# A change to a kernel

A Trainium2 kernel in Tile for eight cores. Each change is traced through the code before it is run; then its result is given, and at the end why.

## The inputs

From the reference program:

~~~python
kernel_name = 'mk_sandwich_d1_jaxref_r4_ce00f2'
~~~

The reference program's inputs, by name, type and shape, before any split over the cores:

~~~text
L0_attn_x: bfloat16 [8, 1024, 256]
L0_attn_norm_w: bfloat16 [256]
L0_attn_in_proj_w: bfloat16 [3080, 256]
L0_attn_conv_w: bfloat16 [2560, 4]
L0_attn_conv_b: bfloat16 [2560]
L0_attn_dt_bias: bfloat16 [8]
L0_attn_A_log: bfloat16 [8]
L0_attn_D_skip: bfloat16 [8]
L0_attn_gnorm_w: bfloat16 [512]
L0_attn_out_proj_w: bfloat16 [256, 512]
L0_ffn_W_up: bfloat16 [1024, 256]
L0_ffn_W_down: bfloat16 [256, 1024]
L0_ffn_W_q: bfloat16 [512, 256]
L0_ffn_keys: bfloat16 [4, 64, 2, 64]
L0_ffn_down_embed: bfloat16 [1024, 256]
L0_ffn_up_embed: bfloat16 [1024, 256]
~~~

## The kernel

This version passes the check below.

~~~python
from concourse import mybir
import concourse.bass as bass
from concourse.bass_primitives import MemoryType
F32 = mybir.dt.float32
BF = mybir.dt.bfloat16
U32 = mybir.dt.uint32
A = mybir.AluOpType
AF = mybir.ActivationFunctionType
AX = mybir.AxisListType
EPS = 1e-5
def input_shard_spec():
    return {"L0_attn_x": (("core_a", "core_b", "hbm"), None, None)}
def kernel(tc, ins, outs):
    nc = tc.nc
    V, S, P, T = nc.vector, nc.scalar, nc.gpsimd, nc.tensor
    out = outs[0]
    x_in = ins["L0_attn_x"]
    import contextlib
    def merge(*gens):
        live = [[g, n, 0, *(span or (0.0, 1.0))] for g, n, *span in gens]
        while live:
            it = min(live, key=lambda q: q[3] + (q[4] - q[3]) * (q[2] + 0.5) / q[1])
            try:
                next(it[0])
                it[2] += 1
            except StopIteration:
                live.remove(it)
    with contextlib.ExitStack() as es:
        es2 = contextlib.ExitStack()
        cp = es.enter_context(tc.sbuf_pool(name="const", bufs=1))
        pp_ = es.enter_context(tc.psum_pool(name="ps", bufs=2))
        def bank(stream, dtype=F32):
            return pp_.tile([128, 512 if dtype == F32 else 1024], dtype, name="ps" + stream)
        order = {"silu": [], "exp": [], "open": False}
        def behind(ins, earlier):
            for e in earlier:
                tc.add_manual_dep(ins.ins, e.ins.name, mybir.DependencyInfo(mybir.DependencyClass.NoSync, mybir.DependencyReason.DATA))
        def silu(*a, **k):
            order["open"] = False
            ins = S.activation(*a, AF.Silu, **k)
            behind(ins, order["exp"])
            order["silu"].append(ins)
        def exp(*a, **k):
            ins = S.activation(*a, AF.Exp, **k)
            if not order["open"]:
                order["open"] = True
                order["exp"] = []
                order["prev"], order["silu"] = order["silu"], []
            behind(ins, order["prev"])
            order["exp"].append(ins)
        ident = cp.tile([128, 128], BF, name="ident")
        ones = cp.tile([128, 128], BF, name="ones")
        triS = cp.tile([128, 128], BF, name="triS")
        m01 = cp.tile([128, 128], BF, name="m01")
        big = cp.tile([128, 128], BF, name="big")
        mhalf = cp.tile([128, 8], F32, name="mhalf")
        V.memset(ones[:], 1.0)
        V.memset(mhalf[:], -0.5)
        P.affine_select(out=ident[:], in_=ones[:], pattern=[[-1, 128]], compare_op=A.is_equal, fill=0.0, base=0, channel_multiplier=1)
        P.affine_select(out=triS[:], in_=ones[:], pattern=[[-1, 128]], compare_op=A.is_gt, fill=0.0, base=0, channel_multiplier=1)
        P.affine_select(out=m01[:], in_=ones[:], pattern=[[1, 128]], compare_op=A.is_ge, fill=0.0, base=0, channel_multiplier=-1)
        V.memset(big[:], 0.0)
        P.affine_select(out=big[:], in_=big[:], pattern=[[1, 128]], compare_op=A.is_ge, fill=-30000.0, base=0, channel_multiplier=-1)
        warm = bank("D")
        for _ in range(14):
            T.matmul(warm[:].rearrange("p (h l) -> p h l", h=4), ones[:], ones[:].unsqueeze(1).to_broadcast([128, 4, 128]), start=True, stop=True)
        xb = cp.tile([128, 8, 256], BF, name="xb")
        winT = cp.tile([128, 2, 3080], BF, name="winT")
        wupT = cp.tile([128, 2, 1024], BF, name="wupT")
        deT = cp.tile([128, 2, 1024], BF, name="deT")
        wqkT = cp.tile([128, 2, 512], BF, name="wqkT")
        wdT = cp.tile([128, 8, 256], BF, name="wdT")
        ue = cp.tile([128, 8, 256], BF, name="ue")
        woT = cp.tile([128, 4, 256], BF, name="woT")
        d8 = cp.tile([128, 8], BF, name="d8")
        dtb = cp.tile([128, 8], BF, name="dtb")
        alog = cp.tile([128, 8], BF, name="alog")
        dsk32 = cp.tile([128, 4], F32, name="dsk32")
        par = cp.tile([128, 106], BF, name="par")
        par32 = cp.tile([128, 26], F32, name="par32")
        cb32, nw32, gw32 = par32[:, 0:20], par32[:, 20:22], par32[:, 22:26]
        ws = es2.enter_context(tc.sbuf_pool(name="work", bufs=2))
        sm = es2.enter_context(tc.sbuf_pool(name="small", bufs=2))
        t2 = es2.enter_context(tc.sbuf_pool(name="t2", bufs=2))
        xcp = es2.enter_context(tc.sbuf_pool(name="xcp", bufs=3))
        stg_cm = tc.sbuf_pool(name="stg", bufs=1)
        stg = stg_cm.__enter__()
        def t2k(name):
            return t2.tile([128, 8, 128], BF, name=name)
        w_in = ins["L0_attn_in_proj_w"]
        win = stg.tile([128, 24, 256], BF, name="win")
        wdt = stg.tile([8, 256], BF, name="wdt")
        parA = stg.tile([20, 512], BF, name="parA")
        parB = cp.tile([128, 128], BF, name="parB")
        V.memset(parB[:], 0.0)
        x_v = x_in[0].rearrange("(c p) d -> p c d", p=128)
        def load_win(eng, j0, j1):
            eng.dma_start(out=win[:, j0:j1, :], in_=w_in[j0 * 128:j1 * 128, :].rearrange("(j p) d -> p j d", p=128))
        nc.sync.dma_start(out=xb[:, 0:2, :], in_=x_v[:, 0:2, :])
        nc.sync.dma_start(out=xb[:, 2:8, :], in_=x_v[:, 2:8, :])
        nc.scalar.dma_start(out=wdt[:], in_=w_in[3072:3080, :])
        nc.scalar.dma_start(out=parB[20:22, :], in_=ins["L0_attn_norm_w"][:].rearrange("(j p) -> j p", p=128))
        nc.scalar.dma_start(out=parA[:], in_=ins["L0_attn_conv_w"][:, :].rearrange("(j p) k -> j (p k)", p=128))
        load_win(nc.sync, 4, 8)
        load_win(nc.sync, 8, 12)
        load_win(nc.sync, 16, 20)
        nc.scalar.dma_start(out=parB[0:20, :], in_=ins["L0_attn_conv_b"][:].rearrange("(j p) -> j p", p=128))
        nc.scalar.dma_start(out=parB[22:26, :], in_=ins["L0_attn_gnorm_w"][:].rearrange("(j p) -> j p", p=128))
        load_win(nc.sync, 12, 16)
        load_win(nc.sync, 20, 24)
        nc.scalar.dma_start(out=dtb[:], in_=ins["L0_attn_dt_bias"][:].partition_broadcast(128))
        nc.scalar.dma_start(out=alog[:], in_=ins["L0_attn_A_log"][:].partition_broadcast(128))
        load_win(nc.sync, 0, 4)
        nc.scalar.dma_start(out=d8[:], in_=ins["L0_attn_D_skip"][:].partition_broadcast(128))
        wo = stg.tile([128, 2, 512], BF, name="wo")
        wup = stg.tile([128, 8, 256], BF, name="wup")
        de = stg.tile([128, 8, 256], BF, name="de")
        wd = stg.tile([128, 2, 1024], BF, name="wd")
        wq = stg.tile([128, 4, 256], BF, name="wq")
        kk = stg.tile([64, 2, 4, 64], BF, name="kk")
        nc.sync.dma_start(out=wo[:], in_=ins["L0_attn_out_proj_w"][:, :].rearrange("(j p) d -> p j d", p=128))
        nc.sync.dma_start(out=wq[:], in_=ins["L0_ffn_W_q"][:, :].rearrange("(j p) d -> p j d", p=128))
        for pp in range(2):
            nc.sync.dma_start(out=kk[:, pp], in_=ins["L0_ffn_keys"][:, :, pp, :].rearrange("h k n -> k h n"))
        nc.sync.dma_start(out=wup[:], in_=ins["L0_ffn_W_up"][:, :].rearrange("(j p) d -> p j d", p=128))
        nc.sync.dma_start(out=de[:], in_=ins["L0_ffn_down_embed"][:, :].rearrange("(j p) d -> p j d", p=128))
        nc.sync.dma_start(out=ue[:], in_=ins["L0_ffn_up_embed"][:, :].rearrange("(j p) d -> p j d", p=128))
        nc.sync.dma_start(out=wd[:], in_=ins["L0_ffn_W_down"][:, :].rearrange("(j p) d -> p j d", p=128))
        uT = cp.tile([128, 2, 1024], BF, name="uT")
        mv = cp.tile([128, 8, 2], F32, name="mv")
        pin = cp.tile([128, 2, 8], F32, name="pin")
        pout = cp.tile([128, 2, 8], F32, name="pout")
        rr, rstd = pout[:, 0, :], pout[:, 1, :]
        irs = cp.tile([128, 8], F32, name="irs")
        rs2 = cp.tile([128, 8], F32, name="rs2")
        def ln_group(c0, c1):
            for c in range(c0, c1):
                st = sm.tile([128, 6], F32, name="st")
                V.bn_stats(st[:], xb[:, c, :])
                V.bn_aggr(mv[:, c, :], st[:])
            V.tensor_scalar(pin[:, 0, c0:c1], mv[:, c0:c1, 1], 1.0 + EPS, EPS * EPS, op0=A.mult, op1=A.add)
            P.tensor_tensor(pout[:, 0, c0:c1], pin[:, 0, c0:c1], mhalf[:, c0:c1], op=A.pow)
            V.tensor_scalar(pin[:, 1, c0:c1], mv[:, c0:c1, 1], EPS, None, op0=A.add)
        def u_chunk(c):
            ut = sm.tile([128, 256], BF, name="hb")
            V.tensor_scalar(ut[:], xb[:, c, :], mv[:, c, 0:1], rr[:, c:c + 1], op0=A.subtract, op1=A.mult)
            pt = bank("B", BF)
            for k in range(2):
                T.transpose(pt[:, k * 128:(k + 1) * 128], ut[:, k * 128:(k + 1) * 128], ident[:])
            V.tensor_copy(uT[:, :, c * 128:(c + 1) * 128], pt[:, 0:256].rearrange("p (k t) -> p k t", k=2))
        ln_group(0, 2)
        pt = bank("C", BF)
        av = parA[:].rearrange("j (p k) -> j p k", k=4)
        for k in range(4):
            T.transpose(pt[:, k * 20:(k + 1) * 20], av[:, :, k], ident[0:20, 0:20])
        T.transpose(pt[:, 80:106], parB[0:26, :], ident[0:26, 0:26])
        V.tensor_copy(par[:], pt[:, 0:106])
        V.tensor_copy(par32[:], pt[:, 80:106])
        cwv = par[:, 0:80].rearrange("p (k j) -> p j k", k=4)
        pt = bank("C", BF)
        for k in range(2):
            T.transpose(pt[:, k * 8:(k + 1) * 8], wdt[:, k * 128:(k + 1) * 128], ident[0:8, 0:8])
        for k in range(2):
            V.tensor_scalar(winT[:, k, 3072:3080], pt[:, k * 8:(k + 1) * 8], nw32[:, k:k + 1], None, op0=A.mult)
        def prep_in(g):
            for k in range(2):
                pt = bank("D", BF)
                for j in range(4):
                    T.transpose(pt[:, j * 128:(j + 1) * 128], win[:, g * 4 + j, k * 128:(k + 1) * 128], ident[:])
                S.activation(winT[:, k, g * 512:(g + 1) * 512], pt[:, 0:512], AF.Copy, scale=nw32[:, k:k + 1])
        u_chunk(0)
        u_chunk(1)
        diag = cp.tile([128, 20, 4, 128], BF, name="diag")
        diagD = cp.tile([128, 4, 128], BF, name="diagD")
        last_pow = []
        def prep_diag(eng, j):
            ins = eng.tensor_tensor(diag[:, j], ident[:].unsqueeze(1).to_broadcast([128, 4, 128]), cwv[:, j, :].unsqueeze(2).to_broadcast([128, 4, 128]), op=A.mult)
            if eng is P:
                behind(ins, last_pow)
        nA = cp.tile([128, 8], F32, name="nA")
        xr = cp.tile([128, 8, 8], F32, name="xr")
        ab = cp.tile([128, 64], F32, name="ab")
        ee = cp.tile([128, 64], F32, name="ee")
        uu = cp.tile([128, 64], F32, name="uu")
        dd = cp.tile([128, 64], F32, name="dd")
        lu = cp.tile([128, 64], F32, name="lu")
        rc = cp.tile([128, 64], F32, name="rc")
        z0 = cp.tile([128, 64], F32, name="z0")
        dt = cp.tile([128, 8, 8], F32, name="dt")
        abf = cp.tile([128, 8, 8], BF, name="abf")
        wgt = cp.tile([128, 8, 8], F32, name="wgt")
        def prep_u():
            ln_group(2, 8)
            last_pow.append(P.tensor_tensor(rstd, pin[:, 1, :], mhalf[:], op=A.pow))
            for c in range(2, 8):
                u_chunk(c)
            pdt = bank("B")
            for c in range(8):
                for k in range(2):
                    T.matmul(pdt[:, c * 8:(c + 1) * 8], uT[:, k, c * 128:(c + 1) * 128], winT[:, k, 3072:3080], start=(k == 0), stop=(k == 1))
            exp(nA[:], alog[:])
            V.tensor_tensor(xr[:], pdt[:, 0:64].rearrange("p (c h) -> p c h", c=8), dtb[:].unsqueeze(1).to_broadcast([128, 8, 8]), op=A.add)
            xrf = xr[:].rearrange("p c h -> p (c h)")
            V.tensor_scalar(ab[:], xrf, -1.0, None, op0=A.mult)
            V.tensor_tensor(ab[:], ab[:], xrf, op=A.min)
            exp(ee[:], ab[:])
        dl_all = cp.tile([128, 8, 8], F32, name="dl_all")
        ebd = es.enter_context(tc.tile_pool(name="dram", bufs=1, space=MemoryType.DRAM)).tile([64, 128], BF, name="ebd")
        def load_eb(c):
            eb = t2k("eb")
            exps[("eb", c)] = eb
            nc.sync.dma_start(out=eb[:].rearrange("p h l -> p (h l)"), in_=ebd[c * 8:(c + 1) * 8, :].rearrange("h l -> (h l)").partition_broadcast(128))
        def prep_dt():
            xrf = xr[:].rearrange("p c h -> p (c h)")
            V.tensor_scalar(uu[:], ee[:], 2.0, None, op0=A.add)
            V.reciprocal(rc[:], uu[:])
            V.tensor_tensor(lu[:], ee[:], rc[:], op=A.mult)
            V.tensor_tensor(dd[:], lu[:], lu[:], op=A.mult)
            V.tensor_scalar(z0[:], dd[:], 1.0 / 17, None, op0=A.mult)
            yield
            for kk_ in range(7, 0, -1):
                V.scalar_tensor_tensor(z0[:], z0[:], 1.0 / (2 * kk_ + 1), dd[:], op0=A.add, op1=A.mult)
                if kk_ % 2:
                    yield
            V.scalar_tensor_tensor(lu[:], z0[:], 1.0, lu[:], op0=A.add, op1=A.mult)
            V.tensor_scalar(lu[:], lu[:], 2.0, None, op0=A.mult)
            dtf = dt[:].rearrange("p c h -> p (c h)")
            V.tensor_scalar(ab[:], xrf, 0.0, None, op0=A.max)
            V.tensor_tensor(dtf, lu[:], ab[:], op=A.add)
            V.tensor_scalar(nA[:], nA[:], -1.0, None, op0=A.mult)
            V.tensor_tensor(abf[:], dt[:], nA[:].unsqueeze(1).to_broadcast([128, 8, 8]), op=A.mult)
            make_R(0)
            make_R(1)
            V.tensor_tensor(rs2[:], rstd, rstd, op=A.mult)
            V.reciprocal(irs[:], rstd)
            for e in range(2):
                V.tensor_copy(dsk32[e * 64:(e + 1) * 64, :], d8[e * 64:(e + 1) * 64, :].rearrange("p (r e) -> p r e", e=2)[:, :, e])
            for r in range(4):
                P.tensor_scalar(diagD[:, r, :], ident[:], dsk32[:, r:r + 1], None, op0=A.mult)
            yield
        def prep_w():
            pw = bank("B")
            T.matmul(pw[:, 0:64], triS[:], abf[:].rearrange("p c h -> p (c h)"), start=True, stop=True)
            exp(ee[:], pw[:, 0:64])
            V.tensor_tensor(wgt[:].rearrange("p c h -> p (c h)"), ee[:], dt[:].rearrange("p c h -> p (c h)"), op=A.mult)
            pc = bank("B")
            af = abf[:].rearrange("p c h -> p (c h)")
            T.matmul(pc[0:64, 0:128], af, m01[:], start=True, stop=True)
            T.matmul(pc[:, 128:192], ones[:], af, start=True, stop=True)
            ebT = cp.tile([64, 128], BF, name="ebT")
            exp(ebT[:], pc[0:64, 0:128])
            exp(dl_all[:].rearrange("p c h -> p (c h)"), pc[:, 128:192])
            nc.sync.dma_start(out=ebd[:], in_=ebT[:])
            stage_E(0, "B")
            stage_E(1, "B")
            load_eb(1)
        def prep_ffn():
            for jj in range(4):
                pt = bank("C", BF)
                for i in range(2):
                    T.transpose(pt[:, i * 128:(i + 1) * 128], wo[:, i, jj * 128:(jj + 1) * 128], ident[:])
                S.activation(woT[:, jj, :], pt[:, 0:256], AF.Copy, scale=gw32[:, jj:jj + 1])
                yield
            kbd = stg.tile([128, 4, 128], BF, name="kbd")
            P.memset(kbd[:], 0.0)
            pt = bank("C", BF)
            for q in range(4):
                pp, hp = q // 2, q % 2
                T.transpose(pt[:, q * 64:(q + 1) * 64], kk[:, pp, hp * 2:hp * 2 + 2, :].rearrange("k h n -> k (h n)"), ident[0:64, 0:64])
            for e in range(2):
                V.tensor_copy(kbd[e * 64:(e + 1) * 64, :, e * 64:(e + 1) * 64], pt[e * 64:(e + 1) * 64, 0:256].rearrange("p (q k) -> p q k", q=4))
            yield
            for k in range(2):
                pq = bank("C")
                for q in range(4):
                    T.matmul(pq[:, q * 128:(q + 1) * 128], wq[:, q, k * 128:(k + 1) * 128], kbd[:, q, :], start=True, stop=True)
                V.tensor_copy(wqkT[:, k, :], pq[:])
            yield
            for src, dst in ((wup, wupT), (de, deT)):
                for k in range(2):
                    pt = bank("C", BF)
                    for j in range(8):
                        T.transpose(pt[:, j * 128:(j + 1) * 128], src[:, j, k * 128:(k + 1) * 128], ident[:])
                    V.tensor_copy(dst[:, k, :], pt[:])
                    yield
            for jj in range(2):
                pt = bank("C", BF)
                for j in range(4):
                    for i in range(2):
                        T.transpose(pt[:, (j * 2 + i) * 128:(j * 2 + i + 1) * 128], wd[:, i, (jj * 4 + j) * 128:(jj * 4 + j + 1) * 128], ident[:])
                V.tensor_copy(wdT[:, jj * 4:(jj + 1) * 4, :], pt[:].rearrange("p (j d) -> p j d", j=4))
                yield
        halo = cp.tile([128, 2, 20, 3], BF, name="halo")
        H = cp.tile([128, 8, 64], F32, name="H")
        NHP = 2
        hpads = [cp.tile([128, 8, 128], BF, name=f"hpad{i}") for i in range(NHP)]
        xpads = [cp.tile([128, 8, 128], BF, name=f"xpad{i}") for i in range(NHP)]
        def padded(t):
            b = t[:, 0, 0:64]
            return bass.AP(b.tensor, b.offset, [list(b.ap[0]), [256, 4], [192, 2], [1, 64]])
        for t in hpads + xpads:
            V.memset(t[:], 0.0)
        x1 = cp.tile([128, 8, 256], F32, name="x1")
        mine = cp.tile([128, 8, 256], BF, name="mine")
        bufs = {}
        TILES = [0, 1, 2, 3] + [j for h in range(8) for j in (4 + h, 12 + h)]
        turn = [0]
        def stage_A(c0, m):
            n = 128 * m
            g = 512 // n
            sl = slice(c0 * 128, c0 * 128 + n)
            zs = ws.tile([128, 4, 256], BF, name="zs")
            xT = ws.tile([128, 4, 256], BF, name="xT")
            BC = ws.tile([128, 8, 2, 256], BF, name="BC")
            for i in range(m):
                q = slice(i * 128, (i + 1) * 128)
                bufs[c0 + i] = (zs[:, :, q], xT[:, :, q], BC[:, :, 0, q], BC[:, :, 1, q])
            pp = turn[0]
            turn[0] = 1 - pp
            def inproj(cols):
                ps = bank("A")
                for e, col in enumerate(cols):
                    for k in range(2):
                        T.matmul(ps[:, e * n:(e + 1) * n], winT[:, k, col:col + 128], uT[:, k, sl], start=(k == 0), stop=(k == 1))
                return ps
            def conv(i, xc):
                pc = bank("A")
                for e in range(g):
                    j = TILES[i + e]
                    o = pc[:, e * n:(e + 1) * n]
                    if m == 1:
                        T.matmul(o, parB[:], ident[:, j:j + 1].to_broadcast([128, 128]), start=True, stop=False)
                    for k in range(4):
                        T.matmul(o, diag[:, j, k, :], xc[:, e, k:k + n], start=(m > 1 and k == 0), stop=(k == 3))
                if m == 1:
                    dst = xT[:, :, 0:n] if i == 0 else BC[:, (i - 4) // 2:(i - 4) // 2 + 2, :, 0:n].rearrange("p h b t -> p (h b) t")
                    silu(dst, pc[:].rearrange("p (e t) -> p e t", e=4))
                else:
                    for e in range(g):
                        j = TILES[i + e]
                        dst = xT[:, j, :] if j < 4 else BC[:, (j - 4) % 8, (j - 4) // 8, :]
                        silu(dst, pc[:, e * n:(e + 1) * n], bias=cb32[:, j:j + 1])
            prev = None
            for i in range(0, 20, g):
                if c0 == 0 and i in (0, 4, 12):
                    for q in {0: (1,), 4: (2, 4), 12: (3, 5)}[i]:
                        prep_in(q)
                ps = inproj([512 + j * 128 for j in TILES[i:i + g]])
                xc = xcp.tile([128, 524], BF, name="xc")
                xc = xc[:, 0:g * (n + 3)].rearrange("p (e t) -> p e t", e=g)
                if c0 == 0:
                    P.memset(xc[:, :, 0:3], 0.0)
                else:
                    P.tensor_copy(xc[:, :, 0:3], halo[:, pp, i:i + g])
                pv = ps[:].rearrange("p (e t) -> p e t", e=g)
                S.activation(xc[:, :, 3:n + 3], pv, AF.Copy)
                if c0 + m < 8:
                    V.tensor_copy(halo[:, 1 - pp, i:i + g], pv[:, :, n - 3:n])
                if c0 == 0:
                    for e in range(g):
                        prep_diag(V if e % 2 == 0 or i < 1 else P, TILES[i + e])
                if prev is not None:
                    conv(*prev)
                prev = (i, xc)
                yield
            conv(*prev)
            yield
            if c0 == 0:
                prep_in(0)
            for q in range(0, 4, g):
                ps = inproj([(q + e) * 128 for e in range(g)])
                silu(zs[:, q:q + g, 0:n], ps[:].rearrange("p (e t) -> p e t", e=g))
                yield
        exps = {}
        def make_R(c):
            R = t2k("R")
            P.tensor_tensor(R[:], m01[:].unsqueeze(1).to_broadcast([128, 8, 128]), abf[:, c, :].unsqueeze(2).to_broadcast([128, 8, 128]), op=A.mult)
            exps[("R", c)] = R
        def stage_E(c, stream="C"):
            R = exps[("R", c)]
            dec = t2k("dec")
            exps[c] = dec
            for hh in range(2):
                hs = slice(hh * 4, hh * 4 + 4)
                ps = bank(stream)
                T.matmul(ps[:], triS[:], R[:, hs, :].rearrange("p h l -> p (h l)"), start=True, stop=False)
                T.matmul(ps[:].rearrange("p (h l) -> p h l", h=4), ident[:], big[:].unsqueeze(1).to_broadcast([128, 4, 128]), start=False, stop=True)
                exp(dec[:, hs, :], ps[:].rearrange("p (h l) -> p h l", h=4))
        def stage_B(c):
            zs, xT, BT, CT = bufs[c]
            dec, dl, eb = exps[c], dl_all[:, c, :], exps.get(("eb", c))
            if 1 <= c < 7:
                load_eb(c + 1)
            yz = ws.tile([128, 4, 128], BF, name="yz")
            sq = ws.tile([128, 4, 128], BF, name="sq")
            bufs[("y", c)] = (yz, sq)
            if 0 < c < 7:
                P.tensor_tensor(H[:], H[:], dl.unsqueeze(2).to_broadcast([128, 8, 64]), op=A.mult)
            px = bank("B", BF)
            for r in range(4):
                T.transpose(px[:, r * 128:(r + 1) * 128], xT[:, r, :], ident[:])
            xpad = xpads[c % NHP]
            xw = sm.tile([128, 8, 64], BF, name="xw")
            pxv = px[:, 0:512].rearrange("p (h q) -> p h q", h=8)
            V.tensor_tensor(padded(xpad), px[:, 0:512].rearrange("p (r e q) -> p r e q", r=4, e=2), dt[:, c, :].rearrange("p (r e) -> p r e", e=2).unsqueeze(3).to_broadcast([128, 4, 2, 64]), op=A.mult)
            V.tensor_tensor(xw[:], pxv, wgt[:, c, :].unsqueeze(2).to_broadcast([128, 8, 64]), op=A.mult)
            yield
            pb = bank("B", BF)
            for h in range(8):
                T.transpose(pb[:, h * 128:(h + 1) * 128], BT[:, h, :], ident[:])
            bt = t2k("bt")
            S.activation(bt[:].rearrange("p h g -> p (h g)"), pb[:], AF.Copy)
            yield
            sdt = t2k("sdt")
            ce = t2k("ce")
            for hh in range(2):
                hs = slice(hh * 4, hh * 4 + 4)
                ps = bank("B")
                for h in range(hh * 4, hh * 4 + 4):
                    T.matmul(ps[:, (h % 4) * 128:(h % 4 + 1) * 128], BT[:, h, :], CT[:, h, :], start=True, stop=True)
                V.tensor_tensor(sdt[:, hs, :], ps[:].rearrange("p (h l) -> p h l", h=4), dec[:, hs, :], op=A.mult)
                yield
            if c > 0:
                P.tensor_tensor(ce[:], CT, eb[:], op=A.mult)
            yield
            if c < 7:
                pS = bank("B")
                for h in range(8):
                    T.matmul(pS[:, h * 64:(h + 1) * 64], bt[:, h, :], xw[:, h, :], start=True, stop=True)
                pSv = pS[:].rearrange("p (h q) -> p h q", h=8)
                if c > 0:
                    V.tensor_tensor(H[:], H[:], pSv, op=A.add)
                else:
                    V.tensor_copy(H[:], pSv)
                P.tensor_copy(padded(hpads[(c + 1) % NHP]), H[:].rearrange("p (r e) q -> p r e q", e=2))
                yield
            hpad = hpads[c % NHP]
            py = bank("B")
            for r in range(4):
                o = py[:, r * 128:(r + 1) * 128]
                T.matmul(o, diagD[:, r, :], xT[:, r, :], start=True, stop=False)
                for h in (2 * r, 2 * r + 1):
                    last = (h == 2 * r + 1) and c == 0
                    T.matmul(o, xpad[:, h, :], sdt[:, h, :], start=False, stop=last)
                if c > 0:
                    for h in (2 * r, 2 * r + 1):
                        T.matmul(o, hpad[:, h, :], ce[:, h, :], start=False, stop=(h == 2 * r + 1))
            V.tensor_tensor(yz[:], py[:].rearrange("p (r l) -> p r l", r=4), zs[:], op=A.mult)
            P.tensor_tensor(sq[:], yz[:], yz[:], op=A.mult)
            yield
        def rsqrt_of(src, scale, name):
            z = sm.tile([128, 1], F32, name=name + "z")
            t = sm.tile([128, 1], F32, name=name + "t")
            y = sm.tile([128, 1], F32, name=name + "y")
            V.tensor_scalar(z[:], src, -0.5 * scale, -0.5 * EPS, op0=A.mult, op1=A.add)
            V.tensor_scalar(y[:].bitcast(U32), z[:].bitcast(U32), -0.5, 2667010527.0, op0=A.mult, op1=A.add)
            for _ in range(2):
                V.scalar_tensor_tensor(t[:], y[:], z[:], y[:], op0=A.mult, op1=A.mult)
                V.scalar_tensor_tensor(y[:], t[:], 1.5, y[:], op0=A.add, op1=A.mult)
            return y
        def ln_stats(src, name, scale=1.0, scale_ap=None):
            st = sm.tile([128, 6], F32, name="st")
            m2 = sm.tile([128, 2], F32, name=name + "m")
            V.bn_stats(st[:], src)
            V.bn_aggr(m2[:], st[:])
            var = m2[:, 1:2]
            if scale_ap is not None:
                V.tensor_tensor(var, var, scale_ap, op=A.mult)
            return m2, rsqrt_of(var, scale, name)
        dpool = []
        def stage_C(c):
            yz, sq = bufs[("y", c)]
            hT = ws.tile([128, 2, 128], BF, name="hT")
            po = bank("C")
            for j in range(4):
                T.matmul(po[:, 256:257], sq[:, j, :], ones[:, 0:1], start=(j == 0), stop=(j == 3))
            for j in range(4):
                T.matmul(po[:, 0:256], yz[:, j, :], woT[:, j, :], start=(j == 0), stop=(j == 3))
            rg = rsqrt_of(po[:, 256:257], 1.0 / 512, "g")
            yield
            v = sm.tile([128, 256], F32, name="v")
            V.tensor_tensor(rg[:], rg[:], irs[:, c:c + 1], op=A.mult)
            V.scalar_tensor_tensor(v[:], po[:, 0:256], rg[:], xb[:, c, :], op0=A.mult, op1=A.add)
            m2, rs = ln_stats(v[:], "a", scale_ap=rs2[:, c:c + 1])
            yield
            V.tensor_tensor(rs[:], rs[:], rstd[:, c:c + 1], op=A.mult)
            v2 = sm.tile([128, 256], F32, name="v2")
            V.tensor_scalar(v2[:], v[:], m2[:, 0:1], rs[:], op0=A.subtract, op1=A.mult)
            V.tensor_tensor(x1[:, c, :], v2[:], xb[:, c, :], op=A.add)
            m2, rs = ln_stats(x1[:, c, :], "b")
            yield
            hb = sm.tile([128, 256], BF, name="hb")
            V.tensor_scalar(hb[:], x1[:, c, :], m2[:, 0:1], rs[:], op0=A.subtract, op1=A.mult)
            pt = bank("C", BF)
            for k in range(2):
                T.transpose(pt[:, k * 128:(k + 1) * 128], hb[:, k * 128:(k + 1) * 128], ident[:])
            V.tensor_copy(hT[:], pt[:, 0:256].rearrange("p (k t) -> p k t", k=2))
            bufs[("h", c)] = hT
            yield
        def stage_K(c):
            hT = bufs[("h", c)]
            fp, tk, dq = dpool
            psim = bank("C")
            for k in range(2):
                T.matmul(psim[:], hT[:, k, :], wqkT[:, k, :], start=(k == 0), stop=(k == 1))
            pv = psim[:].rearrange("p (g k) -> p g k", g=8)
            t8 = tk.tile([128, 8, 8], F32, name="t8")
            for g in range(8):
                V.max(t8[:, g, :], pv[:, g, :])
            ed = dq.tile([128, 8, 64], F32, name="ed")
            V.tensor_tensor(ed[:], pv, t8[:, :, 0:1].to_broadcast([128, 8, 64]), op=A.subtract)
            te8 = tk.tile([128, 8, 8], F32, name="te8")
            V.tensor_tensor(te8[:], t8[:], t8[:, :, 0:1].to_broadcast([128, 8, 8]), op=A.subtract)
            ix = tk.tile([128, 4, 8], U32, name="ix")
            for h in range(4):
                V.max_index(ix[:, h, :], t8[:, h, :], pv[:, h, :])
            exp(te8[:], te8[:])
            exp(ed[:], ed[:])
            if c + 3 < 8:
                stage_E(c + 3)
            yield
            cand = tk.tile([128, 4, 8, 8], F32, name="cand")
            V.tensor_tensor(cand[:], te8[:, 0:4, :].unsqueeze(3).to_broadcast([128, 4, 8, 8]), te8[:, 4:8, :].unsqueeze(2).to_broadcast([128, 4, 8, 8]), op=A.mult)
            te = tk.tile([128, 4, 8], F32, name="te")
            for h in range(4):
                V.max(te[:, h, :], cand[:, h, :, :].rearrange("p i j -> p (i j)"))
            zz = tk.tile([128, 4], F32, name="zz")
            V.tensor_reduce(out=zz[:], in_=te[:], axis=AX.X, op=A.add)
            rz = tk.tile([128, 4], F32, name="rz")
            V.reciprocal(rz[:], zz[:])
            fl = tk.tile([128, 4, 8], F32, name="fl")
            V.tensor_scalar(fl[:], ix[:], 15.5, None, op0=A.is_ge)
            V.tensor_tensor(fl[:], fl[:], rz[:].unsqueeze(2).to_broadcast([128, 4, 8]), op=A.mult)
            pc = tk.tile([128, 4, 64], F32, name="pc")
            cf = cand[:].rearrange("p h i j -> p h (i j)")
            V.tensor_tensor(pc[:], cf, te[:, :, 7:8].to_broadcast([128, 4, 64]), op=A.is_ge)
            P.tensor_tensor(pc[:], pc[:], cf, op=A.mult)
            pcv = pc[:].rearrange("p h (i j) -> p (h i) j", j=8)
            P.tensor_tensor(pcv, pcv, fl[:].rearrange("p h i -> p (h i)").unsqueeze(2).to_broadcast([128, 32, 8]), op=A.mult)
            yield
            aT = dq.tile([128, 8, 128], BF, name="aT")
            for n in range(2):
                ps = bank("C")
                for j in range(4):
                    for k in range(2):
                        T.matmul(ps[:, j * 128:(j + 1) * 128], wupT[:, k, (n * 4 + j) * 128:(n * 4 + j + 1) * 128], hT[:, k, :], start=(k == 0), stop=(k == 1))
                silu(aT[:, n * 4:(n + 1) * 4, :], ps[:].rearrange("p (j t) -> p j t", j=4))
                yield
            dot = dq.tile([128, 1024], BF, name="dot")
            dlast = tk.tile([128, 1], F32, name="dlast")
            for n in range(2):
                pd = bank("C")
                for k in range(2):
                    T.matmul(pd[:], hT[:, k, :], deT[:, k, n * 512:(n + 1) * 512], start=(k == 0), stop=(k == 1))
                S.activation(dot[:, n * 512:(n + 1) * 512], pd[:], AF.Copy)
                if n == 1:
                    V.tensor_copy(dlast[:], pd[:, 511:512])
                yield
            bufs[("d", c)] = (ed, te, rz, fl, pc, aT, dot, dlast)
        def stage_D(c):
            ed, te, rz, fl, pc, aT, dot, dlast = bufs[("d", c)]
            fp, tk, dq = dpool
            us = []
            for h in range(4):
                eg = fp.tile([128, 16, 64], F32, name="eg")
                for q in (slice(0, 8), slice(8, 16)):
                    P.tensor_tensor(eg[:, q, :], ed[:, h, q].unsqueeze(2).to_broadcast([128, 8, 64]), ed[:, 4 + h, :].unsqueeze(1).to_broadcast([128, 8, 64]), op=A.mult)
                egf = eg[:].rearrange("p a b -> p (a b)")
                pg = dq.tile([128, 1024], BF, name="pg")
                V.scalar_tensor_tensor(pg[:], egf, te[:, h, 7:8], egf, op0=A.is_ge, op1=A.mult)
                V.tensor_tensor(pg[:], pg[:], dot[:], op=A.mult)
                u = dq.tile([128, 1024], BF, name="u", bufs=5)
                silu(u[:], pg[:], scale=rz[:, h:h + 1])
                us.append(u)
                if h == 0:
                    wl = sm.tile([128, 1], F32, name="wl")
                    scr = sm.tile([128, 256], BF, name="scr")
                    silu(scr[:], pc[:].rearrange("p h q -> p (h q)"), scale=dlast[:], accum_out=wl[:])
                yield
            V.tensor_tensor(us[3][:, 1023:1024], us[3][:, 1023:1024], wl[:], op=A.add)
            WT = dq.tile([128, 8, 128], BF, name="WT")
            for n in range(2):
                pw_ = bank("D")
                for j in range(4):
                    for h in range(4):
                        T.matmul(pw_[:, j * 128:(j + 1) * 128], us[h][:, (n * 4 + j) * 128:(n * 4 + j + 1) * 128], ident[:], start=(h == 0), stop=(h == 3))
                S.activation(WT[:, n * 4:(n + 1) * 4, :], pw_[:].rearrange("p (j t) -> p j t", j=4), AF.Copy)
                yield
            pf = bank("D")
            for j in range(8):
                T.matmul(pf[:, 0:256], aT[:, j, :], wdT[:, j, :], start=(j == 0), stop=False)
            for j in range(8):
                T.matmul(pf[:, 0:256], WT[:, j, :], ue[:, j, :], start=False, stop=(j == 7))
            m2, rs = ln_stats(pf[:, 0:256], "f")
            yield
            v3 = sm.tile([128, 256], F32, name="v3")
            nm = sm.tile([128, 1], F32, name="fn")
            V.tensor_scalar(nm[:], m2[:, 0:1], rs[:], -1.0, op0=A.mult, op1=A.mult)
            S.activation(v3[:], pf[:, 0:256], AF.Identity, bias=nm[:], scale=rs[:])
            V.tensor_tensor(mine[:, c, :], v3[:], x1[:, c, :], op=A.add)
            yield
        def gather(c):
            every = evp.tile([128, 8, 256], BF, name="every")
            with tc.collective(replica_groups=[list(range(8))], shared_outs=[every[:]], sems=1) as cc:
                (recv,) = cc.sems
                inc = cc.remote_dma_broadcast_einops(every[:], mine[:, c, :], remote_sem=recv, repeat="R p f -> S p R f")
                cc.wait_inc(recv, inc, acquire=[every[:]])
            nc.sync.dma_start(out=out[:, c * 128:(c + 1) * 128, :].rearrange("r p d -> p r d"), in_=every[:])
        def halves(g, n):
            for _ in range(n):
                try:
                    next(g)
                except StopIteration:
                    return
                yield
        NA, NB, NC, NK, ND = 7, 7, 4, 6, 8
        gf = prep_ffn()
        prep_u()
        merge((stage_A(0, 1), NA), (prep_dt(), 6), (halves(gf, 4), 4))
        prep_w()
        a1, a2, a4, a6 = stage_A(1, 1), stage_A(2, 2), stage_A(4, 2), stage_A(6, 2)
        A_PLAN = {0: ((a1, 7), (a2, 3)), 1: ((a2, 11),), 2: ((a4, 7),), 3: ((a4, 7),), 4: ((a6, 7),), 5: ((a6, 7),)}
        for k in range(11):
            gens = []
            if k == 2:
                stg_cm.__exit__(None, None, None)
                dpool.append(es2.enter_context(tc.sbuf_pool(name="ffn", bufs=2, reuse_waits="tile")))
                dpool.append(es2.enter_context(tc.sbuf_pool(name="topk", bufs=2, reuse_waits="tile")))
                dpool.append(es2.enter_context(tc.sbuf_pool(name="dq", bufs=2, reuse_waits="tile")))
                evp = es2.enter_context(tc.sbuf_pool(name="every", bufs=2, reuse_waits="tile"))
            if k + 1 < 8 and k >= 1:
                make_R(k + 1)
            if k < 8:
                gens.append((stage_B(k), NB))
            if 1 <= k <= 8:
                gens.append((stage_C(k - 1), NC))
            if 2 <= k <= 9:
                gens.append((stage_K(k - 2), NK))
            if k >= 3:
                gens.append((stage_D(k - 3), ND))
            for ga, units in A_PLAN.get(k, ()):
                gens.append((halves(ga, units), units))
            if k < 2:
                gens.append((halves(gf, 4), 4))
            merge(*gens)
            if k == 1:
                stage_E(2)
            if k >= 4:
                gather(k - 4)
        gather(7)
        es2.close()
~~~

## The check

Each version is built for the chip and then run in the instruction-level simulator with its race detector on. The run must end, and the outputs must be finite and agree with the reference within bounds. A version can fail by a data race, a semaphore race, a deadlock, NaN or inf, wrong values, a read of memory that it has not written, or a refusal by the build. The simulator fills memory that was never written with NaN and refuses most reads of bytes that still belong to an earlier tile. Tile gives a tile its slot at its first write; tiles of one tag take their slots in the order in which the code first writes them, while other ready work may be reordered; a deadlock over slots is found when the kernel is built.

## Change 1, to the kernel above

~~~diff
--- before.py
+++ after.py
@@ -188,7 +188,6 @@
         z0 = cp.tile([128, 64], F32, name="z0")
         dt = cp.tile([128, 8, 8], F32, name="dt")
         abf = cp.tile([128, 8, 8], BF, name="abf")
-        wgt = cp.tile([128, 8, 8], F32, name="wgt")
         def prep_u():
             ln_group(2, 8)
             last_pow.append(P.tensor_tensor(rstd, pin[:, 1, :], mhalf[:], op=A.pow))
@@ -242,7 +241,6 @@
             pw = bank("B")
             T.matmul(pw[:, 0:64], triS[:], abf[:].rearrange("p c h -> p (c h)"), start=True, stop=True)
             exp(ee[:], pw[:, 0:64])
-            V.tensor_tensor(wgt[:].rearrange("p c h -> p (c h)"), ee[:], dt[:].rearrange("p c h -> p (c h)"), op=A.mult)
             pc = bank("B")
             af = abf[:].rearrange("p c h -> p (c h)")
             T.matmul(pc[0:64, 0:128], af, m01[:], start=True, stop=True)
@@ -401,9 +399,8 @@
                 T.transpose(px[:, r * 128:(r + 1) * 128], xT[:, r, :], ident[:])
             xpad = xpads[c % NHP]
             xw = sm.tile([128, 8, 64], BF, name="xw")
-            pxv = px[:, 0:512].rearrange("p (h q) -> p h q", h=8)
             V.tensor_tensor(padded(xpad), px[:, 0:512].rearrange("p (r e q) -> p r e q", r=4, e=2), dt[:, c, :].rearrange("p (r e) -> p r e", e=2).unsqueeze(3).to_broadcast([128, 4, 2, 64]), op=A.mult)
-            V.tensor_tensor(xw[:], pxv, wgt[:, c, :].unsqueeze(2).to_broadcast([128, 8, 64]), op=A.mult)
+            P.tensor_tensor(xw[:].rearrange("p (r e) q -> p r e q", e=2), padded(xpad), ee[:, c * 8:(c + 1) * 8].rearrange("p (r e) -> p r e", e=2).unsqueeze(3).to_broadcast([128, 4, 2, 64]), op=A.mult)
             yield
             pb = bank("B", BF)
             for h in range(8):
@@ -429,7 +426,9 @@
                     T.matmul(pS[:, h * 64:(h + 1) * 64], bt[:, h, :], xw[:, h, :], start=True, stop=True)
                 pSv = pS[:].rearrange("p (h q) -> p h q", h=8)
                 if c > 0:
-                    V.tensor_tensor(H[:], H[:], pSv, op=A.add)
+                    Sn = sm.tile([128, 8, 64], F32, name="Sn", bufs=1)
+                    S.activation(Sn[:], pSv, AF.Copy)
+                    P.tensor_tensor(H[:], H[:], Sn[:], op=A.add)
                 else:
                     V.tensor_copy(H[:], pSv)
                 P.tensor_copy(padded(hpads[(c + 1) % NHP]), H[:].rearrange("p (r e) q -> p r e q", e=2))
@@ -446,7 +445,7 @@
                     for h in (2 * r, 2 * r + 1):
                         T.matmul(o, hpad[:, h, :], ce[:, h, :], start=False, stop=(h == 2 * r + 1))
             V.tensor_tensor(yz[:], py[:].rearrange("p (r l) -> p r l", r=4), zs[:], op=A.mult)
-            P.tensor_tensor(sq[:], yz[:], yz[:], op=A.mult)
+            S.activation(sq[:], yz[:], AF.Square)
             yield
         def rsqrt_of(src, scale, name):
             z = sm.tile([128, 1], F32, name=name + "z")
@@ -499,7 +498,7 @@
             yield
         def stage_K(c):
             hT = bufs[("h", c)]
-            fp, tk, dq = dpool
+            fp, tk, dq, evp = dpool
             psim = bank("C")
             for k in range(2):
                 T.matmul(psim[:], hT[:, k, :], wqkT[:, k, :], start=(k == 0), stop=(k == 1))
@@ -559,7 +558,7 @@
             bufs[("d", c)] = (ed, te, rz, fl, pc, aT, dot, dlast)
         def stage_D(c):
             ed, te, rz, fl, pc, aT, dot, dlast = bufs[("d", c)]
-            fp, tk, dq = dpool
+            fp, tk, dq, evp = dpool
             us = []
             for h in range(4):
                 eg = fp.tile([128, 16, 64], F32, name="eg")
@@ -597,10 +596,10 @@
             nm = sm.tile([128, 1], F32, name="fn")
             V.tensor_scalar(nm[:], m2[:, 0:1], rs[:], -1.0, op0=A.mult, op1=A.mult)
             S.activation(v3[:], pf[:, 0:256], AF.Identity, bias=nm[:], scale=rs[:])
-            V.tensor_tensor(mine[:, c, :], v3[:], x1[:, c, :], op=A.add)
+            (P if c < 7 else V).tensor_tensor(mine[:, c, :], v3[:], x1[:, c, :], op=A.add)
             yield
         def gather(c):
-            every = evp.tile([128, 8, 256], BF, name="every")
+            every = dpool[3].tile([128, 8, 256], BF, name="every")
             with tc.collective(replica_groups=[list(range(8))], shared_outs=[every[:]], sems=1) as cc:
                 (recv,) = cc.sems
                 inc = cc.remote_dma_broadcast_einops(every[:], mine[:, c, :], remote_sem=recv, repeat="R p f -> S p R f")
@@ -613,39 +612,32 @@
                 except StopIteration:
                     return
                 yield
+        TB, TC, TK, TD = 0.9, 1.75, 2.5, 3.5
         NA, NB, NC, NK, ND = 7, 7, 4, 6, 8
         gf = prep_ffn()
         prep_u()
         merge((stage_A(0, 1), NA), (prep_dt(), 6), (halves(gf, 4), 4))
         prep_w()
-        a1, a2, a4, a6 = stage_A(1, 1), stage_A(2, 2), stage_A(4, 2), stage_A(6, 2)
-        A_PLAN = {0: ((a1, 7), (a2, 3)), 1: ((a2, 11),), 2: ((a4, 7),), 3: ((a4, 7),), 4: ((a6, 7),), 5: ((a6, 7),)}
-        for k in range(11):
-            gens = []
-            if k == 2:
-                stg_cm.__exit__(None, None, None)
-                dpool.append(es2.enter_context(tc.sbuf_pool(name="ffn", bufs=2, reuse_waits="tile")))
-                dpool.append(es2.enter_context(tc.sbuf_pool(name="topk", bufs=2, reuse_waits="tile")))
-                dpool.append(es2.enter_context(tc.sbuf_pool(name="dq", bufs=2, reuse_waits="tile")))
-                evp = es2.enter_context(tc.sbuf_pool(name="every", bufs=2, reuse_waits="tile"))
-            if k + 1 < 8 and k >= 1:
-                make_R(k + 1)
-            if k < 8:
-                gens.append((stage_B(k), NB))
-            if 1 <= k <= 8:
-                gens.append((stage_C(k - 1), NC))
-            if 2 <= k <= 9:
-                gens.append((stage_K(k - 2), NK))
-            if k >= 3:
-                gens.append((stage_D(k - 3), ND))
-            for ga, units in A_PLAN.get(k, ()):
-                gens.append((halves(ga, units), units))
-            if k < 2:
-                gens.append((halves(gf, 4), 4))
-            merge(*gens)
-            if k == 1:
-                stage_E(2)
-            if k >= 4:
-                gather(k - 4)
-        gather(7)
+        def open_pools():
+            stg_cm.__exit__(None, None, None)
+            for nm in ("ffn", "topk", "dq", "every"):
+                dpool.append(es2.enter_context(tc.sbuf_pool(name=nm, bufs=2, reuse_waits="tile")))
+            yield
+        def once(f, *a):
+            f(*a)
+            yield
+        plan = [(gf, 8, 0.0, 1.2), (open_pools(), 1, 1.3, 1.31), (once(make_R, 2), 1, 0.3, 0.31), (once(stage_E, 2), 1, 0.95, 0.96)]
+        for c in range(8):
+            if 1 <= c < 4:
+                plan.append((stage_A(c, 1), NA, c - 1.0, c + 0.0))
+            elif c in (4, 6):
+                plan.append((stage_A(c, 2), 13, c - 1.3, c + 0.0))
+            plan.append((stage_B(c), NB, c + 0.0, c + TB))
+            plan.append((stage_C(c), NC, c + TB, c + TC))
+            if 3 <= c:
+                plan.append((once(make_R, c), 1, c - 3 + TB, c - 3 + TB + 0.01))
+            plan.append((stage_K(c), NK, c + TC, c + TK))
+            plan.append((stage_D(c), ND, c + TK, c + TD))
+            plan.append((once(gather, c), 1, c + TD + 0.3, c + TD + 0.31))
+        merge(*plan)
         es2.close()
~~~

### Trace

1. The hunks, in order.
 - `wgt` (const, 256 B) and its multiply in `prep_w` go.
 - `stage_B`: `xw` is made on P from `padded(xpad)` and `ee`.
 - `H` update for c > 0: PSUM goes through new tag `Sn` (pool `small`, bufs=1, 2048 B), then a P add. `sq` becomes a ScalarE Square.
 - `dpool` gains a fourth pool, unpacked as `evp`, and `gather` uses `dpool[3]`. `mine` is written on P for c < 7.
 - The k loop becomes one `merge(*plan)` over fractional spans. Stage A is now split 1,1,1,1,2,2, and pool opening is a generator.

2. `xw`. `padded` gives steps 256/192/1 with counts 4/2/64, so head 2r is at 256r and head 2r+1 at 256r+192. V writes that same pattern just before. The output view is [128,4,2,64], as is the `ee` broadcast. `ee` last changes at `exp(ee[:], pw[:, 0:64])` in `prep_w`, so it holds the decay for every B. The result is bf16(px·dt)·ee where it was px·(dt·ee), one extra bf16 rounding. All operands are in SBUF, legal for P. No reference to `wgt` or `pxv` remains.

3. `Sn`. ScalarE reads PSUM and writes SBUF, and P then adds SBUF to SBUF, so P never touches PSUM. With bufs=1 the next write comes one B later, after its single reader. Order is by tracked dependencies. `sq` and `mine` are SBUF too, and the `mine` writer differs by c only.

4. Does A(4) read a halo before A(3) wrote it? A(3,1) spans 2.0 to 3.0 in 7 units with keys 2.071, 2.214, 2.357, 2.5, 2.643, 2.786, 2.929. Its halo writes for i=0..16 are the first five, done at 2.643. A(4,2) has keys 2.75, 2.85, and so on. `turn` flips when each starts, so A(4) reads the half that A(3) wrote. Closed by 2.643 < 2.75.

5. Slots of `zs`, `xT`, `BC` (2 each). A(4) first writes `xT` at its conv, key 2.85, and needs A(2)'s slot. B(2) spans 2.0 to 2.9, and its seventh piece is at 2+0.9·6.5/7 = 2.836, before 2.85. A(2) writes at 1.214 against B(0)'s end 0.836, and A(3) at 2.214 against 1.836. A(6) writes at 4.85, with A(3)'s slot free since 3.836. A(4) ends at 3.95 and A(6) at 5.95, before B(4) at 4.064 and B(6) at 6.064. `xc` has three slots with at most three live at the overlap.

6. `bufs[("d", c)]` is set after K's sixth yield, on its seventh `next`. That key is c+1.75+0.75·6.5/6 = c+2.5625. D's first key is c+2.5+0.5/8 = c+2.5625, a tie. All numbers are exact in binary, and `min` takes the earlier list entry. K(c) is appended before D(c), so the dictionary entry exists. No KeyError.

7. `R` and `dec`.
 - R2 at 0.305, R3 at 0.905, E(2) at 0.955.
 - E(3) sits in K(0) at 1.8125, R4 at 1.905, E(4) at 2.8125. Each R is made before its E, and two slots suffice.
 - dec3 at 1.8125 reuses dec0's or dec1's slot, last read in B(1) at 1.45.
 - `eb`: B(2) loads eb3 at 2.064, and eb1 was read at 1.58.

8. `hT` is written at c+1.644 and read until c+2.4375; the next one in that slot comes at c+3.644. `ed`(c+2) is written at c+3.81, after D(c) at c+3.44. `yz` is read by C at c+1.006 and reused at c+2.836. In bank C, `po` stays live from c+1.006 to c+1.219 while two K tiles of c−1 pass through the other bank, each read in its own piece. Gather(c) at c+3.805 follows D's `mine` at c+3.4375. No slot cycle appears. The `behind` edges all point to earlier traced instructions.

9. Opening the pools. `gf` has 12 pieces, 4 used earlier and 8 left over 0 to 1.2; the last key is 1.125 and its end 1.275. `open_pools` runs at 1.305, and K(0) first uses `dpool` at 1.8125. `stg` is still the last pool opened when it exits.

10. Space after opening, bytes per partition, small tiles rounded to 32.
 - const: large tiles 85024 (xb 4096, winT 12320, wupT 4096, deT 4096, wqkT 2048, wdT 4096, ue 4096, woT 2048, uT 4096, diag 20480, diagD 1024, H 2048, four pads 8192, x1 8192, mine 4096). The masks add 1280, parB 256, seven [128,64] scratch 1792, xr/dt/dl_all/ebT 1024, and the rest about 1184. Total 90560.
 - work: (2048+2048+8192+1024+1024+512)·2 = 29696.
 - small: 5696·2 = 11392, plus `Sn` 2048 = 13440.
 - t2: 6·2048·2 = 24576. xcp: 1056·3 = 3168.
 - ffn 8192, topk 3040·2 = 6080, dq 5·2048·2 + 5·2048 = 30720, every 8192.
 Sum: 90560+29696+13440+24576+3168 = 161440, plus 53184 = 214624.

11. The Trainium skill (SBUF page) states 224 KiB active less 16 KiB of DMA descriptor scratch, about 208 KiB usable, which is 212992 B. The sum exceeds that by 1632. Without any rounding it is 213420, still 428 over. Does the same count agree with the passing code? There `wgt` adds 256 and `Sn` is absent: 214624 − 2048 + 256 = 212832, which fits with 160 bytes to spare. The count is consistent, and the net growth of 1792 crosses the limit.

12. Before opening, `stg` (32256) on 161440 gives 193696, which fits. The overflow therefore concerns the `ffn`/`topk`/`dq`/`every` set, beside which `small` stays open until `es2.close()`.

13. Weighing: the schedule, halo, slots and operands all close, some narrowly (2.836 against 2.85, and the exact tie). The fault that remains is space, certain on every schedule if the usable size is 208 KiB; the "about" in that figure is the main doubt. The forecast is that the build refuses for lack of SBUF.

Verdict before the run: the build refuses it (chance of passing: 29 in 100).

### Result

The version was refused by the build.

~~~text
ValueError: Not enough space for pool "every" with 8 kb per partition, max_allocated=0 in MemoryType.SB. There was 6.25 kb per partition left
Pool allocated at kernel.py:703
~~~

## Trying a fix

Steps 10 to 12 found it: pool "every" asks for 8 kb, 6.25 kb is left, so 1792 bytes are missing, exactly `Sn` less `wgt`. The repair must free that much; setup-only scratch in `const` can move to `stg`, which closes first.

~~~diff
--- before.py
+++ after.py
@@ -179,12 +179,12 @@
                 behind(ins, last_pow)
         nA = cp.tile([128, 8], F32, name="nA")
-        xr = cp.tile([128, 8, 8], F32, name="xr")
-        ab = cp.tile([128, 64], F32, name="ab")
+        xr = stg.tile([128, 8, 8], F32, name="xr")
+        ab = stg.tile([128, 64], F32, name="ab")
         ee = cp.tile([128, 64], F32, name="ee")
-        uu = cp.tile([128, 64], F32, name="uu")
-        dd = cp.tile([128, 64], F32, name="dd")
-        lu = cp.tile([128, 64], F32, name="lu")
-        rc = cp.tile([128, 64], F32, name="rc")
-        z0 = cp.tile([128, 64], F32, name="z0")
+        uu = stg.tile([128, 64], F32, name="uu")
+        dd = stg.tile([128, 64], F32, name="dd")
+        lu = stg.tile([128, 64], F32, name="lu")
+        rc = stg.tile([128, 64], F32, name="rc")
+        z0 = stg.tile([128, 64], F32, name="z0")
         dt = cp.tile([128, 8, 8], F32, name="dt")
         abf = cp.tile([128, 8, 8], BF, name="abf")
@@ -246,5 +246,5 @@
             T.matmul(pc[0:64, 0:128], af, m01[:], start=True, stop=True)
             T.matmul(pc[:, 128:192], ones[:], af, start=True, stop=True)
-            ebT = cp.tile([64, 128], BF, name="ebT")
+            ebT = stg.tile([64, 128], BF, name="ebT")
             exp(ebT[:], pc[0:64, 0:128])
             exp(dl_all[:].rearrange("p c h -> p (c h)"), pc[:, 128:192])
~~~

Seven scratch tiles of 256 bytes give 1792, and `ebT` adds 256, so 2048 bytes leave `const` against 1792 missing. All are last used in `prep_u`, `prep_dt` or `prep_w`, before `open_pools`; `ee` stays, since every `stage_B` reads it. The total before opening is unchanged. Later pools wait for the moved tiles as they do for other `stg` tiles. The remaining risk is a fault in the new schedule, although its slots and halo order close when recounted. Chance of passing: 85 in 100.

The patched version passed the check.

The run confirms that freeing 2048 bytes from `const` lets "every" open with both its buffers; the patched version was not run on a chip. The patch cures the fault and keeps the whole change. Its price is that tiles opened over the moved scratch also wait for its last uses. Moving `ebT` was not tested alone: the seven other tiles free exactly 1792 bytes. `par`, last read in `stage_A(0, 1)`, could move too.

## Why change 1 failed

The deciding rule is that all pools open at once must fit in the partition together; the message shows it, and the Trainium skill's SBUF page gives the usable size as about 208 KiB.

What protected the passing kernel was room: its pools open at that point differed only by the two tiles, so the last pool just fitted. "every" opens last, after `stg` closes, and so is the one that fails.

On a chip. The build refuses this version, so no program exists and nothing reaches a chip.

The trace in hindsight. The forecast before the first run was right, and by the true cause. Steps 10 to 12 decided it, by adding every open pool and taking the net growth.

The figures in step 11 counted from 212992 do not hold as measures of the room, each by 160 bytes. "The sum exceeds that by 1632" is right as a subtraction from 212992, but the shortage in the message is 1792 bytes. "which fits with 160 bytes to spare" is false, since the passing kernel had about 0 bytes to spare. The tile sums recount to 214624 as written, so the 160 bytes lie outside the printed tiles, in the rounding, or in a limit slightly below 212992.

Step 9 is also wrong to call `stg` "the last pool opened": the pool `dram` is opened after it. `stg` is the last SBUF pool opened, which is what the reuse of its space needs.

The result settles step 13's doubt over "about" 208 KiB. The patched version's pass also fits the closures of steps 4 to 9, whose schedule the patch leaves unchanged in the code.

To carry over. When a change adds or enlarges a tile in a pool that stays open beside pools opened later, add up all open pools in bytes against the limit, and compare the net growth with the room the passing kernel had at its last pool; here 1792 bytes were enough to fail.
